# A change to a kernel

A Trainium2 kernel in raw Bass. Each change is traced through the code before it is run; then its result is given, and at the end why.

## The inputs

From the reference program:

~~~python
kernel_name = 'mk_adj_resnorm_d1_adj_r2_44ead8'
_drawn_inputs = setup_inputs
def setup_inputs(seed: int=0):
    np.random.seed(seed)
    _w = jnp.asarray
    def _rec_inputs():
        import jax
        import jax.numpy as jnp
        _gk = jax.random.key(seed)
        x = -1.394e-06 + 0.9999 * jax.random.normal(jax.random.fold_in(_gk, 1), (4096, 256), jnp.float32)
        _a = jax.random.bernoulli(jax.random.fold_in(_gk, 2), 0.000976562, (4096, 4096))
        _a = jnp.logical_or(_a, jnp.swapaxes(_a, -1, -2))
        _a = jnp.logical_or(_a, jnp.eye(4096, dtype=bool))
        adj = _a
        return (x, adj)
    x, adj = _rec_inputs()
    def _L0_gnn_setup():
        import jax, jax.numpy as jnp
        import numpy as np
        import math
        N = 4096
        D_IN = 256
        LOCAL_D = 256
        GLOBAL_D = 256
        key = jax.random.key(seed)
        ks = jax.random.split(key, 16)
        s = 1.0 / math.sqrt(D_IN)
        adj = jax.random.bernoulli(ks[0], 0.01, (N, N))
        adj = adj | jnp.eye(N, dtype=bool)
        return {'adj_matrix': adj, 'x': jax.random.normal(ks[1], (N, D_IN), jnp.float32), 'masked_x': jax.random.normal(ks[2], (N, D_IN), jnp.float32), 'Wlq': jax.random.normal(ks[3], (D_IN, LOCAL_D), jnp.float32) * s, 'Wlk': jax.random.normal(ks[4], (D_IN, LOCAL_D), jnp.float32) * s, 'Wlv': jax.random.normal(ks[5], (D_IN, D_IN), jnp.float32) * s, 'blv': jax.random.normal(ks[6], (D_IN,), jnp.float32) * 0.01, 'Wgq': jax.random.normal(ks[7], (D_IN, GLOBAL_D), jnp.float32) * s, 'Wgk': jax.random.normal(ks[8], (D_IN, GLOBAL_D), jnp.float32) * s, 'Wgv': jax.random.normal(ks[9], (D_IN, D_IN), jnp.float32) * s, 'bgv': jax.random.normal(ks[10], (D_IN,), jnp.float32) * 0.01, 'Wes': jax.random.normal(ks[11], (D_IN, 1), jnp.float32) * s, 'Wev': jax.random.normal(ks[12], (D_IN, D_IN), jnp.float32) * s, 'bev': jax.random.normal(ks[13], (D_IN,), jnp.float32) * 0.01}
    _L0_gnn_all = _L0_gnn_setup()
    _L0_gnn_in = {k: v for k, v in _L0_gnn_all.items() if k in ('masked_x', 'Wlq', 'Wlk', 'Wlv', 'blv', 'Wgq', 'Wgk', 'Wgv', 'bgv', 'Wes', 'Wev', 'bev')}
    del _L0_gnn_all
    return {'x': x, 'adj': adj, 'L0_gnn_masked_x': _L0_gnn_in['masked_x'], 'L0_gnn_Wlq': _L0_gnn_in['Wlq'], 'L0_gnn_Wlk': _L0_gnn_in['Wlk'], 'L0_gnn_Wlv': _L0_gnn_in['Wlv'], 'L0_gnn_blv': _L0_gnn_in['blv'], 'L0_gnn_Wgq': _L0_gnn_in['Wgq'], 'L0_gnn_Wgk': _L0_gnn_in['Wgk'], 'L0_gnn_Wgv': _L0_gnn_in['Wgv'], 'L0_gnn_bgv': _L0_gnn_in['bgv'], 'L0_gnn_Wes': _L0_gnn_in['Wes'], 'L0_gnn_Wev': _L0_gnn_in['Wev'], 'L0_gnn_bev': _L0_gnn_in['bev']}
def setup_inputs(seed=0):
    import zlib
    import numpy as np
    out = dict(_drawn_inputs(seed))
    spreads = {}
    factors = {'L0_gnn_blv': 8.0,
     'L0_gnn_Wgq': 8.0,
     'L0_gnn_Wgk': 8.0,
     'L0_gnn_Wgv': 50.544,
     'L0_gnn_bgv': 64.0,
     'L0_gnn_bev': 64.0}
    for name, (base, spread) in spreads.items():
        noise = np.random.default_rng([zlib.crc32(name.encode()), seed]).standard_normal(out[name].shape)
        drawn = base * np.exp(spread * noise) if base else spread * noise
        out[name] = jnp.asarray(drawn.astype(out[name].dtype))
    for name, factor in factors.items():
        out[name] = (out[name] * factor).astype(out[name].dtype)
    return out
~~~

## The kernel

This version passes the check below. Parts that the changes do not touch are left out, as marked.

~~~python
import concourse.bass as bass
from concourse import mybir
from concourse.alu_op_type import AluOpType as ALU
from contextlib import ExitStack
FP32 = mybir.dt.float32
F32R = mybir.dt.float32r
U8 = mybir.dt.uint8
ACT = mybir.ActivationFunctionType
AX = mybir.AxisListType.X
RMAX = bass.bass_isa.ReduceOp.max
P = 128
N = 4096
D = 256
DC = D // P
KT = N // P
QB = 256
NB = N // QB
QT = QB // P
GK = 4
GW = GK * QB
GB = KT // GK
CG = GB // 2
NG = NB * GB
VW = D + 2
EW = D + 2
OW = D + 3
LAG_SHIFT = 5
LAG_LOW = 6
LAG_PV = 7
LW = 512
NL = N // LW
SCALE = 1.0 / 16.0
MASKED = -1e9
EPS = 1e-5
def started(v):
    return not isinstance(v, int) or v > 0
def held_apart(eng, count, passed):
    if not isinstance(count, int):
        eng.sem_inc(passed, 1)
def build(nc, x, xT, mxT, mx, mask, w, out):
    ctx = ExitStack()
    with ctx:
        def sb(name, shape, dt, to=ctx):
            return to.enter_context(nc.sbuf_tensor(name, shape, dt))
        def pb(name, shape, to=ctx):
            return to.enter_context(nc.psum_tensor(name, shape, FP32))
        def sem(name):
            return ctx.enter_context(nc.semaphore(name))
        q_dram = nc.dram_tensor("queries", (NB, P, DC, QB), FP32, kind="Internal").ap()
        e_dram = nc.dram_tensor("self_values", (NB, P, QT, EW), FP32, kind="Internal").ap()
# ... lines 51 to 56 left out
        consts = sb("consts", [P, 4], FP32)
# ... lines 58 to 66 left out
def prologue(nc, sb, pb, sem, xT, mxT, w, mask, q_dram, e_dram, k_hi, k_lo, v_hi, v_lo, g_val, one, consts,
             q_raw, q_in, mask_in, q_loaded, q_hi_done, q_split, mask_loaded):
    WARM = 5
    XS = 4
    own = ExitStack()
    with own:
# ... lines 73 to 103 left out
        LB = LW // QB
# ... lines 105 to 120 left out
        VP = LW // P // 2
        VT = KT // 2
        LT = LW // P
        HL = NL // 2
        def pieces(eng, body):
            body(0, 0)
            body(1, 1)
            with eng.Fori(1, HL) as u:
                body(2 * u, 0)
                body(2 * u + 1, 1)
        def inner(i):
            return not isinstance(i, int) or i >= 0
        block = own.enter_context(nc.Block())
        @block.sync
        def _(sp):
            rows = "(c p) n -> p c n"
            xs = xT.rearrange("(c p) (l n) -> p l c n", p=P, n=LW)
            ms = mxT.rearrange("(c p) (l n) -> p l c n", p=P, n=LW)
            def wide(name):
                return w[name].rearrange("(a n) -> a n", a=1).broadcast_to([P, D])
            def square(name):
                return w[name].rearrange(rows, p=P)
            weights = {0: [(blv[:], wide("blv"), blv_in)],
                       1: [(wlq[:], square("WlqT"), lqk_in), (wlk[:], square("WlkT"), lqk_in)],
                       3: [(wgk[:], square("Wgk"), global_in), (wgq[:], square("WgqT"), global_in)],
                       4: [(wgv[:], square("Wgv"), global_in), (wev[:, :, 0:D], square("Wev"), self_in)],
                       5: [(bgv[:], wide("bgv"), global_in), (wev[:, 0, D:D + 1], w["Wes"][0:P, :], self_in),
                           (wev[:, 1, D:D + 1], w["Wes"][P:D, :], self_in), (bev[:, 0:D], wide("bev"), self_in)]}
            for i in range(NL):
                if i == XS:
                    sp.wait_ge(first_low, DC)
                if i > XS:
                    sp.wait_ge(key_lo, DC * (i - XS))
                sp.dma_start(stage[:, i % XS], xs[:, i]).then_inc(x_staged[i % XS], 16)
                for to, array, done in weights.get(i, []):
                    sp.dma_start(to, array).then_inc(done, 16)
            def load_m(i, h):
                if inner(i - 2):
                    sp.wait_ge(m_lo_done, i - 1)
                    held_apart(sp, i, sp_aside)
                else:
                    sp.wait_ge(key_lo, DC * (NL - XS + h))
                sp.dma_start(stage[:, h], ms[:, bass.ds(i, 1)].squeeze(1)).then_inc(m_staged[h], 16)
            def store(i):
                for n in range(2):
                    sp.wait_ge(q_taken, DC * i + n + 1)
                    held_apart(sp, i, sp_aside)
                    sp.dma_start(q_dram[bass.ds(LB * i, LB), :, n].rearrange("b p n -> p b n"),
                                 q_out[:, n].rearrange("p (b n) -> p b n", n=QB)).then_inc(q_stored[n], 16)
                    sp.wait_ge(e_done, LT * i + QT * (n + 1))
                    held_apart(sp, i, sp_aside)
                    sp.dma_start(e_dram[bass.ds(LB * i + n, 1)].squeeze(0), e_out[:, QT * n:QT * (n + 1)]).then_inc(e_stored[n], 16)
            load_m(0, 0)
            load_m(1, 1)
            with sp.Fori(1, HL) as u:
                for h in range(2):
                    load_m(2 * u + h, h)
                    store(2 * u - 2 + h)
            for n in range(2):
                sp.wait_ge(q_stored[n], 16 * (NL - 2))
            sp.dma_start(q_raw[:], q_dram[0]).then_inc(q_loaded, 16)
            sp.dma_start(mask_in[:, 0], mask[0, 0]).then_inc(mask_loaded[0], 16)
            sp.dma_start(mask_in[:, 1], mask[0, 1]).then_inc(mask_loaded[1], 16)
            for i in range(NL - 2, NL):
                store(i)
        @block.scalar
        def _(act):
            rows = "(c p) n -> p c n"
            act.dma_start(wlv[:], w["Wlv"].rearrange(rows, p=P)).then_inc(wlv_in, 16)
            def keys_high(i):
                act.wait_ge(x_staged[i % XS], 16 * (i // XS + 1))
                for c in range(DC):
                    nc.scalar.activation(k_hi[:, c, LW * i:LW * (i + 1)], stage[:, i % XS, c], ACT.Copy,
                                         accum_out=x_sum[:, c, i:i + 1]).then_inc(key_hi, 1)
            def values_high(i):
                for n in range(VP):
                    t = VP * i + n
                    act.wait_ge(v_added, t + 1)
                    nc.scalar.activation(v_hi[:, 2 * t:2 * t + 2, 0:D], v_raw[:, n], ACT.Copy).then_inc(v_hi_done, 1)
            keys_high(0)
            act.wait_ge(wlv_in, 16)
            nc.scalar.activation(wlv_hi[:], wlv[:], ACT.Copy).then_inc(wlv_split, 1)
            for i in range(1, NL):
                keys_high(i)
                if i >= 2:
                    values_high(i - 2)
            values_high(NL - 2)
            act.wait_ge(mm_made, 1)
            nc.scalar.activation(mm_hi[:], m_ps[:], ACT.Copy, scale=SCALE).then_inc(mm_hi_done, 1)
            def rows_high(i, h):
                act.wait_ge(m_staged[h], 8 * (i - h) + 16)
                if inner(i - 2):
                    act.wait_ge(e_made, LT * (i - 1))
                nc.scalar.activation(m_hi[h][:], stage[:, h], ACT.Copy).then_inc(m_hi_done, 1)
            def take_queries(i, c, before=True):
                act.wait_ge(q_made, DC * i + c + 1)
                if before:
                    act.wait_ge(q_stored[c], 16 * i)
                nc.scalar.activation(q_out[:, c], q_ps[:, c], ACT.Copy).then_inc(q_taken, 1)
            rows_high(0, 0)
            values_high(NL - 1)
            act.wait_ge(g_score_in, 1)
            act.wait_ge(self_in, 64)
            nc.scalar.activation(wev_hi[:], wev[:], ACT.Copy).then_inc(wev_split, 1)
            act.wait_ge(g_val_made, 1)
            rows_high(1, 1)
            for i in range(2):
                for c in range(DC):
                    take_queries(i, c, i > 0)
                rows_high(i + 2, i)
            with act.Fori(1, HL - 1) as u:
                for h in range(2):
                    for c in range(DC):
                        take_queries(2 * u + h, c)
                    rows_high(2 * u + 2 + h, h)
            for c in range(DC):
                take_queries(NL - 2, c)
            act.wait_ge(q_loaded, 16)
            nc.scalar.activation(q_in[:, 0, 0], q_raw[:], ACT.Copy).then_inc(q_hi_done, 1)
            for c in range(DC):
                take_queries(NL - 1, c)
        @block.gpsimd
        def _(pool):
            nc.gpsimd.memset(one[:], 1.0).then_inc(tidy, 1)
            nc.gpsimd.memset(consts[:, 0:2], -0.5).then_inc(tidy, 1)
            nc.gpsimd.memset(consts[:, 2:4], 1.0).then_inc(tidy, 1)
            nc.gpsimd.memset(bev[:, D:EW], 0.0).then_inc(tidy, 1)
            for i in range(1, NL):
                for c in range(DC):
                    pool.wait_ge(key_hi, DC * i + c + 1)
                    at = slice(LW * i, LW * (i + 1))
                    nc.gpsimd.tensor_tensor(k_lo[:, c, at], stage[:, i % XS, c], k_hi[:, c, at], ALU.subtract).then_inc(key_lo, 1)
        @block.vector
        def _(dve):
            nc.vector.memset(zeros[:], 0.0).then_inc(zeros_made, 1)
            dve.wait_ge(tidy, 4)
            nc.vector.tensor_copy(v_hi[:, :, D:VW], one[:, 0:2].unsqueeze(1).broadcast_to([P, KT, 2])).then_inc(tidy, 1)
            for c in range(DC):
                dve.wait_ge(key_hi, c + 1)
# ... lines 260 to 263 left out
            def add_bias(t, n):
                dve.wait_ge(v_made, t + 1)
                if inner(t - VP):
                    dve.wait_ge(v_hi_done, t - VP + 1)
                    dve.wait_ge(v_lo_done, t - VP + 1)
                nc.vector.tensor_tensor(v_raw[:, n], v_ps[:, n], blv[:].unsqueeze(1).broadcast_to([P, 2, D]),
                                        ALU.add).then_inc(v_added, 1)
            def values_low(t, n):
                dve.wait_ge(v_added, t + 1)
                dve.wait_ge(v_hi_done, t + 1)
                at = slice(2 * t, 2 * t + 2)
                nc.vector.tensor_tensor(v_lo[:, at], v_raw[:, n], v_hi[:, at, 0:D], ALU.subtract).then_inc(v_lo_done, 1)
            def body(i):
                for n in range(VP):
                    t = VP * i + n
                    add_bias(t, n)
                    if inner(t - 1):
                        values_low(t - 1, (n - 1) % VP)
            def rows_low(i, h):
                dve.wait_ge(m_hi_done, i + 1)
                if inner(i - 2):
                    dve.wait_ge(e_made, LT * (i - 1))
                nc.vector.tensor_tensor(m_lo[h][:], stage[:, h], m_hi[h][:], ALU.subtract).then_inc(m_lo_done, 1)
# ... lines 287 to 289 left out
            dve.wait_ge(key_hi, DC * NL)
            nc.vector.tensor_reduce(x_bar[:], x_sum[:], AX, ALU.add).then_inc(mean_made, 1)
            dve.wait_ge(mean_made, 1)
            nc.vector.tensor_scalar(x_bar[:], x_bar[:], 1.0 / N, None, ALU.mult).then_inc(mean_made, 1)
            dve.wait_ge(mean_made, 2)
            nc.vector.tensor_copy(x_wide[:], x_bar[:].unsqueeze(2).broadcast_to([P, DC, P])).then_inc(mean_made, 1)
            body(NL - 2)
            dve.wait_ge(mm_hi_done, 1)
# ... lines 298 to 314 left out
            dve.wait_ge(global_in, 64)
            nc.vector.tensor_tensor(g_val[:], g_ps[:, 16:16 + D], bgv[:], ALU.add).then_inc(g_val_done, 1)
            rows_low(1, 1)
            def self_bias(i, before=True):
                for t in range(LT):
                    dve.wait_ge(e_made, LT * i + t + 1)
                    if before and t % QT == 0:
                        dve.wait_ge(e_stored[t // QT], 16 * i)
                    nc.vector.tensor_tensor(e_out[:, t], e_ps[:, t % 2, 0:EW], bev[:], ALU.add).then_inc(e_done, 1)
            self_bias(0, False)
            rows_low(2, 0)
# ... lines 326 to 336 left out
        def _(pe):
            def product(out, hi, lo, rhs_hi, rhs_lo):
                steps = [(c, a, b) for c in range(DC) for a, b in ((hi, rhs_hi), (hi, rhs_lo), (lo, rhs_hi))]
                for n, (c, a, b) in enumerate(steps):
                    last = nc.tensor.matmul(out, a(c), b(c), start=(n == 0), stop=(n == len(steps) - 1))
                return last
            def values(i, n):
                t = VP * i + n
                if n == 0:
                    pe.wait_ge(*((key_lo, DC * i) if i else (first_low, DC)))
                if inner(t - 2):
                    pe.wait_ge(v_added, t - 1)
                for k in range(2):
                    at = slice((2 * t + k) * P, (2 * t + k + 1) * P)
                    last = product(v_ps[:, n, k], lambda c: k_hi[:, c, at], lambda c: k_lo[:, c, at],
                                   lambda c: wlv_hi[:, c], lambda c: wlv_lo[:, c])
                last.then_inc(v_made, 1)
            def body(i, h):
                for n in range(VP):
                    values(i, n)
# ... lines 357 to 390 left out
            def queries(i, h, j):
                if j == 0:
                    pe.wait_ge(m_hi_done, i + 1)
                    pe.wait_ge(m_lo_done, i + 1)
                if inner(i - 1):
                    pe.wait_ge(q_taken, DC * (i - 1) + j + 1)
                at = slice(P * j, P * (j + 1))
                product(q_ps[:, j], lambda c: mm_hi[:, c, at], lambda c: mm_lo[:, c, at],
                        lambda c: m_hi[h][:, c], lambda c: m_lo[h][:, c]).then_inc(q_made, 1)
            def self_values(i, h, t):
                at = slice(P * t, P * (t + 1))
                if inner(i - 1) or t >= 2:
                    pe.wait_ge(e_done, LT * i + t - 1)
                product(e_ps[:, t % 2, 0:EW], lambda c: m_hi[h][:, c, at], lambda c: m_lo[h][:, c, at],
                        lambda c: wev_hi[:, c], lambda c: wev_lo[:, c]).then_inc(e_made, 1)
            def body(i, h):
                for j in range(DC):
                    queries(i, h, j)
                    if not inner(i - 1) and j == 0:
                        pe.wait_ge(wev_split, 2)
                    for t in range(2 * j, 2 * j + 2):
                        self_values(i, h, t)
            pieces(pe, body)
    return [(done, 16 * NL) for done in q_stored + e_stored]
def attention(nc, sb, pb, sem, x, mx, mask, out, q_dram, e_dram, k_hi, k_lo, v_hi, v_lo, g_val, one, consts,
              q_raw, q_in, mask_in, q_loaded, q_hi_done, q_split, mask_loaded, last_stores):
    ring = sb("ring", [P, GB, GW], FP32)
# ... lines 418 to 421 left out
    o_in = sb("o_in", [P, 2, QT, OW + 1], FP32)
    e_in = sb("e_in", [P, QT, EW], FP32)
    mx_in = sb("mx_in", [P, QT, D], FP32)
    y_rows = sb("y_rows", [P, QT, D], FP32)
    tops = sb("tops", [P, QT, 4], FP32)
    neg_max = sb("neg_max", [P, QT], FP32)
    part_w = sb("part_w", [P, QT, 4], FP32)
    part_sum = sb("part_sum", [P, QT, 4], FP32)
    prod = sb("prod", [P, QT, 4], FP32)
    denom = sb("denom", [P, QT], FP32)
    rden = sb("rden", [P, QT], FP32)
    share = sb("share", [P, QT, 4], FP32)
    stats = sb("stats", [P, QT, 6], FP32)
    mean_var = sb("mean_var", [P, QT, 2], FP32)
    var_eps = sb("var_eps", [P, QT], FP32)
    rstd = sb("rstd", [P, QT], FP32)
    shift = sb("shift", [P, QT], FP32)
    s_ps = pb("s_ps", [P, 2, GW])
    o_ps = pb("o_ps", [P, 2, QT, 512])
    mx_loaded, e_loaded, x_loaded, y_stored = sem("mx_loaded"), sem("e_loaded"), sem("x_loaded"), sem("y_stored")
    scores_ready, pv_done = sem("scores_ready"), sem("pv_done")
    slot_filled, chunk_max = sem("slot_filled"), sem("chunk_max")
    masked, top_steps, shifted, lo_ready = sem("masked"), sem("top_steps"), sem("shifted"), sem("lo_ready")
    exp_done, hi_ready = sem("exp_done"), sem("hi_ready")
    o_taken, part_w_ready, scaled, normed = sem("o_taken"), sem("part_w_ready"), sem("scaled"), sem("normed")
    negmax_steps, share_steps, merged, stat_steps, shift_ready = (
        sem("negmax_steps"), sem("share_steps"), sem("merged"), sem("stat_steps"), sem("shift_ready"))
    sums_ready, join_steps = sem("sums_ready"), sem("join_steps")
    summed, y_ready, rstd_steps = sem("summed"), sem("y_ready"), sem("rstd_steps")
    sp_passed, dve_passed, pool_passed = sem("sp_passed"), sem("dve_passed"), sem("pool_passed")
    TOPS = 5
    NEG, SHARE, STAT, SUMS, JOIN = 4, 4, 4, 3, 4 * QT
    def bodies(eng, body, first, last, end=NB):
        for b in range(first):
            body(b)
        with eng.Fori(first, end) as b:
            body(b)
        for b in range(end, last + 1):
            body(b)
    def group(b, j):
        g = b * GB + j
        return g if not isinstance(b, int) or 0 <= g < NG else None
    def ending(b, behind):
        return b - behind if not isinstance(b, int) or 0 <= b - behind < NB else None
    def closes(b):
        return isinstance(b, int) and b == NB - 1
    def drains(b):
        return isinstance(b, int) and b >= NB
    def short_end(e):
        return isinstance(e, int) and e == NB - 1
    def parts_joined(eng, e):
        if short_end(e):
            eng.wait_ge(join_steps, JOIN)
        elif started(e + 1):
            eng.wait_ge(summed, SUMS * (e + 1))
    rows = "(b t p) d -> b p t d"
    x_rows, mx_rows, out_rows = (a.rearrange(rows, t=QT, p=P) for a in (x, mx, out))
    block = nc.Block()
    with block:
        @block.sync
        def _(sp):
            for done, count in last_stores:
                sp.wait_ge(done, count)
            def body(b):
                here, one_back, two_back, three_back = (ending(b, n) for n in range(4))
                def mask_piece(m):
                    if started(GB * b + 2 * m - 2):
                        sp.wait_ge(masked, GB * b + 2 * m - 2)
                        held_apart(sp, b, sp_passed)
                    sp.dma_start(mask_in[:, m % 2], mask[b, m]).then_inc(mask_loaded[m % 2], 16)
                if here is not None and started(b):
                    mask_piece(0)
                if three_back is not None:
                    sp.wait_ge(normed, QT * (three_back + 1))
                    sp.dma_start(out_rows[three_back], y_rows[:]).then_inc(y_stored, 16)
                if here is not None:
                    if not (isinstance(b, int) and b + 1 >= NB):
                        sp.wait_ge(q_split, b + 1)
                        held_apart(sp, b, sp_passed)
                        sp.dma_start(q_raw[:], q_dram[bass.ds(b + 1, 1)].squeeze(0)).then_inc(q_loaded, 16)
                    if started(b):
                        mask_piece(1)
                if two_back is not None:
                    if started(two_back):
                        sp.wait_ge(merged, two_back)
                    sp.dma_start(mx_in[:], mx_rows[two_back]).then_inc(mx_loaded, 16)
                if here is not None:
                    mask_piece(2)
                if two_back is not None:
                    if short_end(two_back):
                        sp.wait_ge(y_stored, 16 * two_back)
                    else:
                        sp.wait_ge(summed, SUMS * (two_back + 1))
                    sp.dma_start(y_rows[:], x_rows[two_back]).then_inc(x_loaded, 16)
                if one_back is not None:
                    if started(one_back):
                        parts_joined(sp, one_back - 1)
                        held_apart(sp, b, sp_passed)
                        sp.wait_ge(e_loaded, 16 * one_back)
                    sp.dma_start(e_in[:], e_dram[one_back]).then_inc(e_loaded, 16)
                if here is not None:
                    mask_piece(3)
            bodies(sp, body, 3, NB + 2, NB - 1)
            sp.wait_ge(y_stored, 16 * NB)
        @block.tensor
        def _(pe):
            def scores(b, j):
                g = group(b, j)
                if g is None:
                    return
                if j == 0:
                    pe.wait_ge(q_split, b + 1)
                if started(g - 1):
                    pe.wait_ge(masked, g - 1)
                par = b % 2
                for k in range(GK):
                    tile = GK * j + k
                    at = slice(P * tile, P * (tile + 1))
                    steps = [(c, a, h) for c in range(DC) for a, h in ((k_hi, 0), (k_hi, 1), (k_lo, 0))]
                    for n, (c, a, h) in enumerate(steps):
                        q = q_in[:, par, h, c] if isinstance(b, int) else q_in[:, bass.ds(par, 1), h, c].squeeze(1)
                        last = nc.tensor.matmul(s_ps[:, j % 2, QB * k:QB * (k + 1)], a[:, c, at], q,
                                                start=(n == 0), stop=(n == len(steps) - 1))
                last.then_inc(scores_ready, 1)
            def weigh(b, j):
                p = group(b, j)
                if p is None:
                    return
                chunk = 2 * b + j // CG
                par = (j // CG) % 2
                pe.wait_ge(lo_ready, p + 1)
                if j % CG == 0:
                    if started(chunk - 1):
                        pe.wait_ge(o_taken, chunk - 1)
                    for t in range(QT):
                        nc.tensor.matmul(o_ps[:, par, t, D + 2:D + 3], c_max[0:1, par, P * t:P * (t + 1)],
                                         one[0:1, 0:1], start=True, stop=True)
                for k in range(GK):
                    tile = GK * (j % GB) + k
                    for t in range(QT):
                        o = o_ps[:, par, t]
                        at = slice(QB * k + P * t, QB * k + P * (t + 1))
                        first = j % CG == 0 and k == 0
                        final = j % CG == CG - 1 and k == GK - 1
                        nc.tensor.matmul(o[:, 0:VW], p_hi[:, j % 2, at], v_hi[:, tile], start=first, stop=False)
                        nc.tensor.matmul(o[:, 0:D], p_hi[:, j % 2, at], v_lo[:, tile], start=False, stop=False)
                        last = nc.tensor.matmul(o[:, 0:VW], p_lo[:, j % 2, at], v_hi[:, tile], start=False, stop=final)
                last.then_inc(pv_done, 1)
            def body(b):
                for j in range(GB):
                    scores(b, j)
                    weigh(b, j - LAG_PV)
            bodies(pe, body, 2, NB)
        @block.vector
        def _(dve):
            def shift_scores(b, j):
                p = group(b, j)
                if p is None:
                    return
                if j % CG == 0:
                    dve.wait_ge(chunk_max, 2 * b + j // CG + 1)
                s = ring[:, j % GB].rearrange("p (k q) -> p k q", q=QB)
                m = c_max[:, (j // CG) % 2].unsqueeze(1).broadcast_to([P, GK, QB])
                nc.vector.tensor_tensor(s, s, m, ALU.subtract).then_inc(shifted, 1)
            def mask_scores(b, j):
                g = group(b, j)
                if g is None:
                    return
                m = j // 2
                dve.wait_ge(scores_ready, g + 1)
                dve.wait_ge(slot_filled, g + 1)
                dve.wait_ge(mask_loaded[m % 2], 16 * (2 * b + m // 2 + 1))
                held_apart(dve, b, dve_passed)
                nc.vector.copy_predicated(ring[:, j], mask_in[:, m % 2, GW * (j % 2):GW * (j % 2 + 1)],
                                          s_ps[:, j % 2]).then_inc(masked, 1)
            def running_max(b, j):
                g, at, done = group(b, j), j % CG, TOPS * (2 * b + j // CG)
                if g is None or at == 0:
                    return
                dve.wait_ge(masked, g + 1)
                if at == 1:
                    if started(done):
                        dve.wait_ge(top_steps, done)
                        dve.wait_ge(chunk_max, 2 * b + j // CG)
                    nc.vector.tensor_tensor(top[:], ring[:, j - 1], ring[:, j], ALU.max).then_inc(top_steps, 1)
                else:
                    dve.wait_ge(top_steps, done + at - 1)
                    nc.vector.tensor_tensor(top[:], top[:], ring[:, j], ALU.max).then_inc(top_steps, 1)
            def fold_max(b, j):
                g, at, done = group(b, j), j % CG, TOPS * (2 * b + j // CG)
                if g is not None and at == CG - 1:
                    dve.wait_ge(top_steps, done + 3)
                    nc.vector.tensor_tensor(top[:, 0:2 * QB], top[:, 0:2 * QB], top[:, 2 * QB:4 * QB],
                                            ALU.max).then_inc(top_steps, 1)
                    dve.wait_ge(top_steps, done + 4)
                    nc.vector.tensor_tensor(top[:, 0:QB], top[:, 0:QB], top[:, QB:2 * QB], ALU.max).then_inc(top_steps, 1)
            def low_parts(b, j):
                p = group(b, j)
                if p is None:
                    return
                dve.wait_ge(hi_ready, p + 1)
                if started(p - 1):
                    dve.wait_ge(pv_done, p - 1)
                nc.vector.tensor_tensor(p_lo[:, j % 2], ring[:, j % GB], p_hi[:, j % 2], ALU.subtract).then_inc(lo_ready, 1)
            def row_max(e):
                dve.wait_ge(o_taken, 2 * (e + 1))
                dve.wait_ge(e_loaded, 16 * (e + 1))
                if started(e):
                    dve.wait_ge(part_w_ready, QT * e)
                for c in range(2):
                    nc.vector.tensor_copy(tops[:, :, c:c + 1], o_in[:, c, :, D + 2:D + 3]).then_inc(negmax_steps, 1)
                nc.vector.tensor_copy(tops[:, :, 2:4], e_in[:, :, D:D + 2]).then_inc(negmax_steps, 1)
                dve.wait_ge(negmax_steps, NEG * e + 3)
                nc.vector.tensor_reduce(neg_max[:], tops[:], AX, ALU.max, negate=True).then_inc(negmax_steps, 1)
            def shares(e):
                dve.wait_ge(part_w_ready, QT * (e + 1))
                dve.wait_ge(sums_ready, 2 * (e + 1))
                nc.vector.tensor_tensor(prod[:], part_w[:], part_sum[:], ALU.mult).then_inc(share_steps, 1)
                dve.wait_ge(share_steps, SHARE * e + 1)
                nc.vector.tensor_reduce(denom[:], prod[:], AX, ALU.add).then_inc(share_steps, 1)
                dve.wait_ge(share_steps, SHARE * e + 2)
                nc.vector.reciprocal(rden[:], denom[:]).then_inc(share_steps, 1)
                dve.wait_ge(share_steps, SHARE * e + 3)
                if started(e):
                    dve.wait_ge(scaled, 4 * QT * e)
                nc.vector.tensor_tensor(share[:], part_w[:], rden[:].unsqueeze(2).broadcast_to([P, QT, 4]),
                                        ALU.mult).then_inc(share_steps, 1)
            def join_parts(e):
                for n, part in enumerate((None, o_in[:, 0], e_in, g_val)):
                    for t in range(QT):
                        total = o_in[:, 1, t, 0:D]
                        if n == 0:
                            dve.wait_ge(share_steps, SHARE * (e + 1))
                            last = nc.vector.tensor_scalar(total, total, share[:, t, 1:2], None, ALU.mult)
                        else:
                            dve.wait_ge(join_steps, QT * (n - 1) + t + 1)
                            one_part = part[:] if n == 3 else part[:, t, 0:D]
                            last = nc.vector.scalar_tensor_tensor(total, one_part, share[:, t, (None, 0, 2, 3)[n]:(None, 1, 3, 4)[n]],
                                                                  total, ALU.mult, ALU.add)
                        last.then_inc(join_steps, 1)
            def merge(e):
                parts_joined(dve, e)
                dve.wait_ge(mx_loaded, 16 * (e + 1))
                nc.vector.tensor_tensor(o_in[:, 1, :, 0:D], o_in[:, 1, :, 0:D], mx_in[:], ALU.max).then_inc(merged, 1)
                if short_end(e):
                    dve.wait_ge(merged, e + 1)
                    dve.wait_ge(x_loaded, 16 * (e + 1))
                    nc.vector.tensor_tensor(o_in[:, 1, :, 0:D], o_in[:, 1, :, 0:D], y_rows[:], ALU.add).then_inc(y_ready, 1)
            def moments(e):
                dve.wait_ge(y_ready, e + 1)
                for t in range(QT):
                    nc.vector.bn_stats(stats[:, t], o_in[:, 1, t, 0:D]).then_inc(stat_steps, 1)
                dve.wait_ge(stat_steps, STAT * e + QT)
                if started(e):
                    dve.wait_ge(rstd_steps, 2 * e)
                    dve.wait_ge(shift_ready, e)
                    held_apart(dve, e, dve_passed)
                for t in range(QT):
                    nc.vector.bn_aggr(mean_var[:, t], stats[:, t]).then_inc(stat_steps, 1)
            def norm_shift(e):
                dve.wait_ge(stat_steps, STAT * (e + 1))
                dve.wait_ge(rstd_steps, 2 * (e + 1))
                if started(e):
                    dve.wait_ge(normed, QT * e)
                nc.vector.scalar_tensor_tensor(shift[:], mean_var[:, :, 0], -1.0, rstd[:], ALU.mult, ALU.mult).then_inc(shift_ready, 1)
            def body(b):
                one_back, two_back = ending(b, 1), ending(b, 2)
                closing, draining = closes(b), drains(b)
                for j in range(GB):
                    if j == 7 and closing:
                        row_max(one_back)
                    mask_scores(b, j)
                    if j == 0 and draining:
                        low_parts(b, j - LAG_LOW)
                    shift_scores(b, j - LAG_SHIFT)
                    if not (j == 0 and draining):
                        low_parts(b, j - LAG_LOW)
                    running_max(b, j)
                    fold_max(b, j)
                    if two_back is not None:
                        early = 1 if draining and not short_end(two_back) else 0
                        if j == 0 - early:
                            shares(two_back)
                        if j == 3 - early:
                            if short_end(two_back):
                                join_parts(two_back)
                            merge(two_back)
                        if j == 4 - early:
                            moments(two_back)
                        if j == 5 - early:
                            norm_shift(two_back)
                    if j == 7 and one_back is not None:
                        if closing:
                            shares(one_back)
                        else:
                            row_max(one_back)
            bodies(dve, body, 3, NB + 1, NB - 1)
        @block.scalar
        def _(act):
            def queries_high(b):
                act.wait_ge(q_loaded, 16 * (b + 1))
                if started(GB * (b - 1)):
                    act.wait_ge(scores_ready, GB * (b - 1))
                nc.scalar.activation(q_in[:, bass.ds(b % 2, 1), 0].squeeze(1), q_raw[:], ACT.Copy).then_inc(q_hi_done, 1)
            def exponentials(b, j):
                p = group(b, j)
                if p is None:
                    return
                act.wait_ge(shifted, p + 1)
                nc.scalar.activation(ring[:, j % GB], ring[:, j % GB], ACT.Exp).then_inc(exp_done, 1)
                act.wait_ge(exp_done, p + 1)
                if started(p - 1):
                    act.wait_ge(pv_done, p - 1)
                nc.scalar.activation(p_hi[:, j % 2], ring[:, j % GB], ACT.Copy).then_inc(hi_ready, 1)
            def take_output(e, c):
                act.wait_ge(pv_done, CG * (2 * e + c + 1))
                if not started(e) and c == 0:
                    for done, count in last_stores:
                        act.wait_ge(done, count)
                if started(e) and c == 0:
                    parts_joined(act, e - 1)
                if started(e) and c == 1:
                    act.wait_ge(normed, QT * e)
                nc.scalar.activation(o_in[:, c, :, 0:OW], o_ps[:, c, :, 0:OW], ACT.Copy).then_inc(o_taken, 1)
            def part_weights(e):
                act.wait_ge(negmax_steps, NEG * e + 4)
                if started(e):
                    act.wait_ge(share_steps, SHARE * e)
                for t in range(QT):
                    nc.scalar.activation(part_w[:, t], tops[:, t], ACT.Exp, bias=neg_max[:, t:t + 1]).then_inc(part_w_ready, 1)
            def scale_parts(e):
                act.wait_ge(share_steps, SHARE * (e + 1))
                if started(e):
                    act.wait_ge(y_stored, 16 * e)
                for t in range(QT):
                    own = (o_in[:, 0, t, 0:D], o_in[:, 1, t, 0:D], e_in[:, t, 0:D])
                    for n, (part, to) in enumerate([(a, a) for a in own] + [(g_val[:], y_rows[:, t])]):
                        nc.scalar.activation(to, part, ACT.Copy, scale=share[:, t, n:n + 1]).then_inc(scaled, 1)
            def normalise(e):
                act.wait_ge(shift_ready, e + 1)
                for t in range(QT):
                    nc.scalar.activation(y_rows[:, t], o_in[:, 1, t, 0:D], ACT.Identity, bias=shift[:, t:t + 1],
                                         scale=rstd[:, t:t + 1]).then_inc(normed, 1)
            def body(b):
                one_back, two_back = ending(b, 1), ending(b, 2)
                for j in range(GB):
                    if two_back is not None:
                        early = 1 if drains(b) and not short_end(two_back) else 0
                        if j == 0 - early:
                            part_weights(two_back)
                        if j == 1 and not drains(b):
                            scale_parts(two_back)
                        if j == 6 - early:
                            normalise(two_back)
                    if one_back is not None:
                        if j == 5:
                            take_output(one_back, 0)
                        if j == 7:
                            take_output(one_back, 1)
                    if j == 2 and ending(b, -1) is not None:
                        queries_high(b + 1)
                    exponentials(b, j - LAG_SHIFT)
                    if j == 7 and closes(b):
                        part_weights(one_back)
            bodies(act, body, 3, NB + 1, NB - 1)
        @block.gpsimd
        def _(pool):
            def fill(slot):
                nc.gpsimd.memset(ring[:, slot], MASKED).then_inc(slot_filled, 1)
            def queries_low(b):
                pool.wait_ge(q_hi_done, b + 1)
                if started(GB * (b - 1)):
                    pool.wait_ge(scores_ready, GB * (b - 1))
                q = q_in[:, bass.ds(b % 2, 1)].squeeze(1)
                nc.gpsimd.tensor_tensor(q[:, 1], q_raw[:], q[:, 0], ALU.subtract).then_inc(q_split, 1)
            def refill(b, j):
                p = group(b, j)
                if p is None or (isinstance(b, int) and p + GB >= NG):
                    return
                pool.wait_ge(lo_ready, p + 1)
                held_apart(pool, p, pool_passed)
                fill(j % GB)
            def all_max(b, j):
                g = group(b, j)
                if g is None:
                    return
                chunk, par = 2 * b + j // CG, j // CG
                pool.wait_ge(top_steps, TOPS * (chunk + 1))
                if started(chunk - 1):
                    pool.wait_ge(shifted, CG * (chunk - 1))
                    pool.wait_ge(pv_done, CG * (chunk - 2) + 1)
                    held_apart(pool, chunk, pool_passed)
                nc.gpsimd.partition_all_reduce(c_max[:, par], top[:, 0:QB], P, RMAX).then_inc(chunk_max, 1)
            def part_sums(e):
                pool.wait_ge(o_taken, 2 * (e + 1))
                if started(e):
                    pool.wait_ge(share_steps, SHARE * e)
                for c in range(2):
                    nc.gpsimd.tensor_tensor(part_sum[:, :, c:c + 1], o_in[:, c, :, D:D + 1], consts[:, 2:4].unsqueeze(2),
                                            ALU.mult).then_inc(sums_ready, 1)
            def scale_parts(e):
                pool.wait_ge(share_steps, SHARE * (e + 1))
                pool.wait_ge(y_stored, 16 * e)
                for t in range(QT):
                    own = (o_in[:, 0, t, 0:D], o_in[:, 1, t, 0:D], e_in[:, t, 0:D])
                    for n, (part, to) in enumerate([(a, a) for a in own] + [(g_val[:], y_rows[:, t])]):
                        nc.gpsimd.tensor_scalar(to, part, share[:, t, n:n + 1], None, ALU.mult).then_inc(scaled, 1)
            def sum_parts(e):
                pool.wait_ge(scaled, 4 * QT * (e + 1))
                nc.gpsimd.tensor_tensor(o_in[:, 1, :, 0:D], o_in[:, 1, :, 0:D], o_in[:, 0, :, 0:D], ALU.add).then_inc(summed, 1)
                pool.wait_ge(summed, SUMS * e + 1)
                nc.gpsimd.tensor_tensor(o_in[:, 1, :, 0:D], o_in[:, 1, :, 0:D], e_in[:, :, 0:D], ALU.add).then_inc(summed, 1)
                pool.wait_ge(summed, SUMS * e + 2)
                nc.gpsimd.tensor_tensor(o_in[:, 1, :, 0:D], o_in[:, 1, :, 0:D], y_rows[:], ALU.add).then_inc(summed, 1)
            def add_x(e):
                pool.wait_ge(merged, e + 1)
                pool.wait_ge(x_loaded, 16 * (e + 1))
                nc.gpsimd.tensor_tensor(o_in[:, 1, :, 0:D], o_in[:, 1, :, 0:D], y_rows[:], ALU.add).then_inc(y_ready, 1)
            def inverse_std(e):
                pool.wait_ge(stat_steps, STAT * (e + 1))
                if started(e):
                    pool.wait_ge(normed, QT * e)
                    held_apart(pool, e, pool_passed)
                nc.gpsimd.tensor_scalar(var_eps[:], mean_var[:, :, 1], EPS, 1.0, ALU.add, ALU.mult).then_inc(rstd_steps, 1)
                pool.wait_ge(rstd_steps, 2 * e + 1)
                nc.gpsimd.tensor_tensor(rstd[:], var_eps[:], consts[:, 0:2], ALU.pow).then_inc(rstd_steps, 1)
            for slot in range(GB):
                fill(slot)
            nc.gpsimd.memset(part_sum[:], 1.0).then_inc(pool_passed, 1)
            pool.wait_ge(pool_passed, 1)
            def body(b):
                one_back, two_back = ending(b, 1), ending(b, 2)
                for j in range(GB):
                    if two_back is not None:
                        if j == 0 and drains(b) and not short_end(two_back):
                            scale_parts(two_back)
                        if j == 2 and not short_end(two_back):
                            sum_parts(two_back)
                        if j == 4 and not short_end(two_back):
                            add_x(two_back)
                        if j == 5:
                            inverse_std(two_back)
                    refill(b, j - LAG_LOW)
                    if j == 7 and one_back is not None:
                        part_sums(one_back)
                    if j % CG == CG - 1:
                        all_max(b, j)
                    if j == 3 and ending(b, -1) is not None:
                        queries_low(b + 1)
            bodies(pool, body, 3, NB + 1, NB - 1)
def kernel(**inputs):
    import numpy as np
# ... lines 874 to 877 left out
    def given(name, a):
        a = np.ascontiguousarray(a)
        arrays["in_" + name] = a
        return nc.dram_tensor("in_" + name, a.shape, mybir.dt.from_np(a.dtype), kind="ExternalInput").ap()
    x = np.asarray(inputs["x"])
    mx = np.asarray(inputs["L0_gnn_masked_x"])
    adj = np.asarray(inputs["adj"])
    mask = adj.T.reshape(GB // 2, 2 * GK, P, NB, QB).transpose(3, 0, 2, 1, 4).reshape(NB, GB // 2, P, 2 * GW)
    w = {}
    for name in ("Wlv", "blv", "Wgk", "Wgv", "bgv", "Wes", "Wev", "bev"):
# ... lines 888 to 891 left out
    out = nc.dram_tensor("result", (N, D), FP32, kind="ExternalOutput").ap()
# ... lines 893 to 896 left out
~~~

## The check

Each version is built for the chip and then run in the instruction-level simulator with its race detector on. The run must end, and the outputs must be finite and agree with the reference within bounds. A version can fail by a data race, a semaphore race, a deadlock, NaN or inf, wrong values, a read of memory that it has not written, or a refusal by the build. The simulator fills memory that was never written with NaN and refuses most reads of bytes that still belong to an earlier tile.

## Change 1, to the kernel above

~~~diff
--- before.py
+++ after.py
@@ -469,6 +469,14 @@
         return isinstance(b, int) and b >= NB
     def short_end(e):
         return isinstance(e, int) and e == NB - 1
+    def freed(slot, width):
+        return ring[:, slot, 0:QT * width].rearrange("p (t n) -> p t n", t=QT)
+    def sums_of(e, c):
+        return freed(0, OW + 1) if c == 1 and short_end(e) else o_in[:, c]
+    def x_of(e):
+        return freed(1 + e - (NB - 2), D) if x_in_ring(e) else y_rows[:]
+    def x_in_ring(e):
+        return isinstance(e, int) and e >= NB - 2
     def parts_joined(eng, e):
         if short_end(e):
             eng.wait_ge(join_steps, JOIN)
@@ -508,11 +516,11 @@
                 if here is not None:
                     mask_piece(2)
                 if two_back is not None:
-                    if short_end(two_back):
-                        sp.wait_ge(y_stored, 16 * two_back)
+                    if x_in_ring(two_back):
+                        sp.wait_ge(lo_ready, NG - GB + 2 + two_back - (NB - 2))
                     else:
                         sp.wait_ge(summed, SUMS * (two_back + 1))
-                    sp.dma_start(y_rows[:], x_rows[two_back]).then_inc(x_loaded, 16)
+                    sp.dma_start(x_of(two_back), x_rows[two_back]).then_inc(x_loaded, 16)
                 if one_back is not None:
                     if started(one_back):
                         parts_joined(sp, one_back - 1)
@@ -629,7 +637,7 @@
                 if started(e):
                     dve.wait_ge(part_w_ready, QT * e)
                 for c in range(2):
-                    nc.vector.tensor_copy(tops[:, :, c:c + 1], o_in[:, c, :, D + 2:D + 3]).then_inc(negmax_steps, 1)
+                    nc.vector.tensor_copy(tops[:, :, c:c + 1], sums_of(e, c)[:, :, D + 2:D + 3]).then_inc(negmax_steps, 1)
                 nc.vector.tensor_copy(tops[:, :, 2:4], e_in[:, :, D:D + 2]).then_inc(negmax_steps, 1)
                 dve.wait_ge(negmax_steps, NEG * e + 3)
                 nc.vector.tensor_reduce(neg_max[:], tops[:], AX, ALU.max, negate=True).then_inc(negmax_steps, 1)
@@ -647,9 +655,10 @@
                 nc.vector.tensor_tensor(share[:], part_w[:], rden[:].unsqueeze(2).broadcast_to([P, QT, 4]),
                                         ALU.mult).then_inc(share_steps, 1)
             def join_parts(e):
+                sums = sums_of(e, 1)
                 for n, part in enumerate((None, o_in[:, 0], e_in, g_val)):
                     for t in range(QT):
-                        total = o_in[:, 1, t, 0:D]
+                        total = sums[:, t, 0:D]
                         if n == 0:
                             dve.wait_ge(share_steps, SHARE * (e + 1))
                             last = nc.vector.tensor_scalar(total, total, share[:, t, 1:2], None, ALU.mult)
@@ -662,15 +671,16 @@
             def merge(e):
                 parts_joined(dve, e)
                 dve.wait_ge(mx_loaded, 16 * (e + 1))
-                nc.vector.tensor_tensor(o_in[:, 1, :, 0:D], o_in[:, 1, :, 0:D], mx_in[:], ALU.max).then_inc(merged, 1)
+                rows = sums_of(e, 1)[:, :, 0:D]
+                nc.vector.tensor_tensor(rows, rows, mx_in[:], ALU.max).then_inc(merged, 1)
                 if short_end(e):
                     dve.wait_ge(merged, e + 1)
                     dve.wait_ge(x_loaded, 16 * (e + 1))
-                    nc.vector.tensor_tensor(o_in[:, 1, :, 0:D], o_in[:, 1, :, 0:D], y_rows[:], ALU.add).then_inc(y_ready, 1)
+                    nc.vector.tensor_tensor(rows, rows, x_of(e), ALU.add).then_inc(y_ready, 1)
             def moments(e):
                 dve.wait_ge(y_ready, e + 1)
                 for t in range(QT):
-                    nc.vector.bn_stats(stats[:, t], o_in[:, 1, t, 0:D]).then_inc(stat_steps, 1)
+                    nc.vector.bn_stats(stats[:, t], sums_of(e, 1)[:, t, 0:D]).then_inc(stat_steps, 1)
                 dve.wait_ge(stat_steps, STAT * e + QT)
                 if started(e):
                     dve.wait_ge(rstd_steps, 2 * e)
@@ -698,23 +708,22 @@
                         low_parts(b, j - LAG_LOW)
                     running_max(b, j)
                     fold_max(b, j)
+                    if j == 7 and draining and one_back is not None:
+                        row_max(one_back)
                     if two_back is not None:
-                        early = 1 if draining and not short_end(two_back) else 0
-                        if j == 0 - early:
+                        late = 2 if draining and not short_end(two_back) else 0
+                        if j == 0:
                             shares(two_back)
-                        if j == 3 - early:
+                        if j == 3 + late:
                             if short_end(two_back):
                                 join_parts(two_back)
                             merge(two_back)
-                        if j == 4 - early:
+                        if j == 4 + late:
                             moments(two_back)
-                        if j == 5 - early:
+                        if j == 5 + late:
                             norm_shift(two_back)
-                    if j == 7 and one_back is not None:
-                        if closing:
-                            shares(one_back)
-                        else:
-                            row_max(one_back)
+                    if j == 7 and one_back is not None and not closing and not draining:
+                        row_max(one_back)
             bodies(dve, body, 3, NB + 1, NB - 1)
         @block.scalar
         def _(act):
@@ -740,9 +749,9 @@
                         act.wait_ge(done, count)
                 if started(e) and c == 0:
                     parts_joined(act, e - 1)
-                if started(e) and c == 1:
+                if started(e) and c == 1 and not short_end(e):
                     act.wait_ge(normed, QT * e)
-                nc.scalar.activation(o_in[:, c, :, 0:OW], o_ps[:, c, :, 0:OW], ACT.Copy).then_inc(o_taken, 1)
+                nc.scalar.activation(sums_of(e, c)[:, :, 0:OW], o_ps[:, c, :, 0:OW], ACT.Copy).then_inc(o_taken, 1)
             def part_weights(e):
                 act.wait_ge(negmax_steps, NEG * e + 4)
                 if started(e):
@@ -759,25 +768,28 @@
                         nc.scalar.activation(to, part, ACT.Copy, scale=share[:, t, n:n + 1]).then_inc(scaled, 1)
             def normalise(e):
                 act.wait_ge(shift_ready, e + 1)
+                if short_end(e):
+                    act.wait_ge(y_stored, 16 * e)
                 for t in range(QT):
-                    nc.scalar.activation(y_rows[:, t], o_in[:, 1, t, 0:D], ACT.Identity, bias=shift[:, t:t + 1],
+                    nc.scalar.activation(y_rows[:, t], sums_of(e, 1)[:, t, 0:D], ACT.Identity, bias=shift[:, t:t + 1],
                                          scale=rstd[:, t:t + 1]).then_inc(normed, 1)
             def body(b):
                 one_back, two_back = ending(b, 1), ending(b, 2)
                 for j in range(GB):
                     if two_back is not None:
-                        early = 1 if drains(b) and not short_end(two_back) else 0
-                        if j == 0 - early:
+                        if j == 0 and not (drains(b) and not short_end(two_back)):
                             part_weights(two_back)
                         if j == 1 and not drains(b):
                             scale_parts(two_back)
-                        if j == 6 - early:
+                        if j == 6 and not drains(b):
                             normalise(two_back)
                     if one_back is not None:
                         if j == 5:
                             take_output(one_back, 0)
                         if j == 7:
                             take_output(one_back, 1)
+                    if j == 7 and drains(b):
+                        normalise(two_back)
                     if j == 2 and ending(b, -1) is not None:
                         queries_high(b + 1)
                     exponentials(b, j - LAG_SHIFT)
@@ -817,7 +829,7 @@
                 if started(e):
                     pool.wait_ge(share_steps, SHARE * e)
                 for c in range(2):
-                    nc.gpsimd.tensor_tensor(part_sum[:, :, c:c + 1], o_in[:, c, :, D:D + 1], consts[:, 2:4].unsqueeze(2),
+                    nc.gpsimd.tensor_tensor(part_sum[:, :, c:c + 1], sums_of(e, c)[:, :, D:D + 1], consts[:, 2:4].unsqueeze(2),
                                             ALU.mult).then_inc(sums_ready, 1)
             def scale_parts(e):
                 pool.wait_ge(share_steps, SHARE * (e + 1))
@@ -836,7 +848,7 @@
             def add_x(e):
                 pool.wait_ge(merged, e + 1)
                 pool.wait_ge(x_loaded, 16 * (e + 1))
-                nc.gpsimd.tensor_tensor(o_in[:, 1, :, 0:D], o_in[:, 1, :, 0:D], y_rows[:], ALU.add).then_inc(y_ready, 1)
+                nc.gpsimd.tensor_tensor(o_in[:, 1, :, 0:D], o_in[:, 1, :, 0:D], x_of(e), ALU.add).then_inc(y_ready, 1)
             def inverse_std(e):
                 pool.wait_ge(stat_steps, STAT * (e + 1))
                 if started(e):
~~~

### Trace

1. The hunks, in order.
- Helpers: `freed(slot, width)` views a ring slot as [P, 2, width]. `sums_of` gives slot 0 for e=15, c=1. `x_of` gives slot 1 for e=14 and slot 2 for e=15.
- Sync: the x load of e=14 and 15 waits on `lo_ready` and writes the ring.
- Vector: `row_max`, `join_parts`, `merge` and `moments` go through `sums_of`; `merge` also uses `x_of`. Drain order: `shares` at j==0, `merge`/`moments`/`norm_shift` at 5/6/7 for e=14, `row_max(15)` at j==7 ahead of `norm_shift`. `shares(14)` leaves b=15.
- Scalar: `take_output(15,1)` loses its `normed` wait and writes slot 0. `normalise(15)` gains a `y_stored` wait. `normalise` in the drain moves to j==7, after `take_output`.
- Pool: `part_sums` uses `sums_of`, `add_x` uses `x_of`.

2. Shapes. A slot holds GW=1024 floats; `QT * (OW + 1)` is 520 and `QT * D` is 512. The scalar copy has [128,2,259] on both sides. The x DMA has [128,2,256] on both sides. With a loop variable, `short_end` and `x_in_ring` return False, so the loop trips keep `o_in[:, c]` and `y_rows[:]`. No tensor is added. All ring operands are SBUF, so Pool's inability to reach PSUM is not touched.

3. Are slots 0, 1 and 2 dead when reused? The last groups in them are p=120, 121 and 122. `refill` returns when `p + GB >= NG`, so it stops at p=120 and no later memset reaches them. The last reader is `low_parts`: p=120 at b=15 j=6, p=121 at b=15 j=7, p=122 at b=16 j=0. Shift and exponential at b=16 touch p=123..127, slots 3..7. PE reads `p_hi` and `p_lo`, never the ring.

4. x load, e=14: `sp.wait_ge(lo_ready, NG - GB + 2 + two_back - (NB - 2))` is 122, meaning p=121 is finished, slot 1. For e=15 it is 123, p=122, slot 2. `low_parts` itself waits on `hi_ready`, after the scalar exponential and copy of that slot. `running_max` readings precede the fold, `chunk_max` and the shift. Both writes are ordered.

5. x DMA counting. Could two loads share `x_loaded` in flight? At b=16 Sync first waits `normed` 28, after `add_x(13)` saw 224. At b=17 it waits `normed` 30, after `add_x(14)` saw 240. The earlier load has landed each time, as the Trainium skill's DMA page requires by asking for the full count.

6. Slot 0 write. `take_output(15,1)` waits `pv_done` 128. The weigh of p=127 needs `lo_ready` 128, hence slot 0's last read is done. Its dropped wait, `normed` 30, protected `o_in[:, 1]` for `normalise(14)`; that buffer is no longer its target. PSUM bank reads still follow `pv_done`.

7. Readers of slot 0. `row_max(15)` waits `o_taken` 32 and reads column 258, written since OW=259. `part_sums(15)` waits the same and reads column 256. `join_parts` writes columns 0:256 after `shares(15)`, which waits `sums_ready` 32 and `part_w_ready` 32. `merge(15)` waits `join_steps` 8, `mx_loaded` 256, then `merged` 16 and `x_loaded` 256. `moments` waits `y_ready` 16. `normalise(15)` waits `shift_ready` 16. No stale `o_in[:, 1]` use remains for e=15: in `sum_parts` and `scale_parts` that name occurs only for e up to 14.

8. `y_rows` at the end. For e=14, Pool `scale_parts` waits `y_stored` 224, then writes it; the third `sum_parts` step reads it, giving `summed` 45. `merge(14)`, `add_x(14)`, `moments`, `norm_shift` and `normalise(14)` follow in a chain, so the overwrite is ordered. Store 14 waits `normed` 30. `normalise(15)` then waits `y_stored` 16*15=240 before overwriting. Without x in `y_rows`, that new wait is what orders it, and it is there.

9. Does moving `shares(14)` deadlock b=15 or 16? At b=15 j=7 Vector does `row_max(14)`, needing `o_taken` 30 and `e_loaded` 240. Scalar's `take_output(14,1)` comes after `normalise(13)` at j=6 and needs `pv_done` 120; the PE gets p=119 at b=15 j=6, with `lo_ready` 120 set at Vector j=5. Scalar then does exponential 122 and `part_weights(14)`, giving `part_w_ready` 30. Pool does `part_sums(14)` at j=7. Vector at b=16 j=0 does low 122, shift 123, then `shares(14)` with all counts available, giving `share_steps` 60.

10. Rest of b=16. Pool: `scale_parts(14)`, `sum_parts` (45), `add_x(14)`. Vector finishes low 127 at j=5 before `merge(14)`; then `moments(14)` at j=6 needs `y_ready` 15, which Pool makes after `merged` 15 and `x_loaded` 240. Sync reaches that load after `normed` 28, `merged` 14 and `lo_ready` 122, all earlier. Scalar at j=5 waits `pv_done` 124 and `summed` 45; at j=7 `pv_done` 128. PE's p=124 wants `o_taken` 30, already set. None waits on a later item of its own queue.

11. Crossing at j=7: Vector runs `row_max(15)` before `norm_shift(14)`, while Scalar runs `take_output(15,1)` before `normalise(14)`. Could they block? With the old `normed` 30 wait they would: copy needs normalise, which needs the shift, behind `row_max`, behind the copy. The wait is excluded by `not short_end(e)`, so the copy proceeds, `o_taken` reaches 32, `row_max` runs, then the shift. `e_loaded` 256 needs only `summed` 45 and 240, issued at b=16.

12. Drain b=17: `part_weights(15)` at j=0 needs `negmax_steps` 64, set. `shares(15)` wants `scaled` 120, from Pool e=14. Pool's `inverse_std(15)` wants `stat_steps` 64 and `normed` 30. Sync at b=17 waits `normed` 30, stores, loads mx and x. Scalar's `normalise(15)` gets `y_stored` 240 and `shift_ready` 16. Sync's b=18 stores after `normed` 32. Each of `part_weights` and `normalise` runs exactly once for 14 and 15.

13. Small tiles with the new order: `tops` and `neg_max` are rewritten by `row_max(15)` after `part_w_ready` 30; `share` after `scaled` 120; `mean_var` after `rstd_steps` 30 and `shift_ready` 15; `shift` after `normed` 30; `mx_in` after `merged` 15. All keep waits. The compute increments on each semaphore still come from one engine, or pass between engines along the chain (`scaled`, `y_ready`), so none of those counts is ambiguous.

14. Values: for e=15 the same join, max with mx, x addition and normalisation are applied in the same order, only elsewhere. For e=14, x is added from slot 1 rather than `y_rows`.

15. Weighing: no fault found. The riskiest new access is Scalar's write of slot 0 with its `normed` wait removed, closed by `act.wait_ge(pv_done, CG * (2 * e + c + 1))`. The forecast is a pass, with some residual doubt over the detector's view of transitive orders.

Verdict before the run: it passes the check (chance of passing: 88 in 100).

### Result

The version passed the check.

## Why change 1 passed

A near version deadlocked:

~~~text
DeadlockException: Deadlock detected!
simulate(): machine quiescent with 8 timeline(s) still parked — deadlock:
  Core 0: ACT waits for DVE, DVE waits for ACT.
  The program has branches, so an instruction said to be still to come may never run.
  Core 0: ACT is stuck at I-3685 (Activation, kernel.py:774): shift_ready (Sem170) is 14 and must be >= 15. DVE I-3281 (TensorScalarPtr, kernel.py:696) would add 1, but comes 6 instructions after I-3272, where DVE is stuck; 1 more instruction would add to it.
[cut]
~~~

From that version to this one:

~~~diff
--- before.py
+++ after.py
@@ -782,5 +782,5 @@
                         if j == 1 and not drains(b):
                             scale_parts(two_back)
-                        if j == (7 if drains(b) else 6):
+                        if j == 6 and not drains(b):
                             normalise(two_back)
                     if one_back is not None:
@@ -789,4 +789,6 @@
                         if j == 7:
                             take_output(one_back, 1)
+                    if j == 7 and drains(b):
+                        normalise(two_back)
                     if j == 2 and ending(b, -1) is not None:
                         queries_high(b + 1)
~~~

The change could most easily have broken on the first draining trip, b=16, at j==7, where Vector and Scalar cross over e=14 and e=15. Vector now runs `row_max(one_back)` for e=15 before `norm_shift` of e=14. That `row_max` waits `o_taken` 32, whose last increment is Scalar's `take_output(15, 1)`. Scalar's `normalise(14)` waits `shift_ready` 15, which comes from that `norm_shift`.

The cycle is avoided by Scalar's order: `take_output(one_back, 1)` stands first, and `if j == 7 and drains(b): normalise(two_back)` follows it. The copy itself no longer needs `normed` 30, because `not short_end(e)` drops that wait; its target is ring slot 0 instead of `o_in[:, 1]`.

The near version ran `normalise` at j==7 ahead of `take_output`. Its message shows Scalar parked with `shift_ready` 14 against 15, and Vector's increment six instructions behind the one where Vector is stuck. The printed part does not name Vector's semaphore, but it says `DVE waits for ACT`. Of the Scalar counts that `row_max(15)` and `norm_shift(14)` wait on, `part_w_ready` 30 and `normed` 28 are already set, so `o_taken` 32 is the one left. The rule comes from the code and the message: the Vector and Scalar queues are in order, so a wait must not precede, on its own queue, the instruction that lets its producer proceed.

On a chip. No chip run of this version is shown, and a pass in the simulator leaves that open.

The trace in hindsight. The forecast was right. Step 11 decided it: it named the crossing at j=7, and closed it with the removed `normed` wait. It also stated the other half, that Scalar runs `take_output(15,1)` before `normalise(14)`, which is the very difference from the near version; step 1 had noted that order too.

The recounted values hold: `lo_ready` 122 and 123, `summed` 45, `y_stored` 240, `o_taken` 32. Step 14 rested on left-out declarations only to set them aside. The pass settles the doubt about the race detector's view of transitive orders, for the simulator only.

To carry over. When a change moves work at the end of a pipelined loop so that two in-order engines each wait on the other within one trip, write both engines' sequences for that trip side by side and check that every wait's producer is reachable without passing that wait.
